# A change to a kernel

A Trainium2 kernel in raw Bass. Each change is traced through the code before it is run; then its result is given, and at the end why.

## The kernel

This version passes the check below. Parts that the changes do not touch are left out, as marked.

~~~python
from contextlib import ExitStack
import concourse.bass as bass
from concourse import mybir
P = 128
F32 = mybir.dt.float32
F32R = mybir.dt.float32r
ALU = mybir.AluOpType
ACT = mybir.ActivationFunctionType
AX_X = mybir.AxisListType.X
EPS = 1e-5
NEG = -1e30
QU, KU, VU, QC, KC, VC = range(6)
def vit_layer(nc, patches, tok_w, consts, small, w_qkv, w_out, w1, w2, out, dims):
    B, S, D, HEADS, DH, E, DFF, KP = (dims[k] for k in ("B", "S", "D", "HEADS", "DH", "E", "DFF", "KP"))
    T = B * S
    HT = T // 2
    CH = HEADS * DH // P
    CF = DFF // P
    NB = 4
    NG = B // NB
    GT = NB * S
    ROWS = P
    BLK = CH * (NB // 2)
    WIDE = BLK * S
    TT = 96
    NT = T // TT
    NCH = E * CF
    SCALE = float(DH) ** -0.5
    assert D == P and DH == 64 and S <= 64 and WIDE <= 512 and HT <= 512 and NT * TT == T and CF == 4
    with ExitStack() as ctx:
        def sb(name, shape, dt=F32):
            return ctx.enter_context(nc.sbuf_tensor(name, shape, dt))
        def sem(name):
            return ctx.enter_context(nc.semaphore(name))
        ps = ctx.enter_context(nc.psum_tensor("ps", [P, 8, 512], F32))
        patch_sb = sb("patch_sb", [P, KP, T])
        tok_w_sb = sb("tok_w_sb", [P, KP, D])
        const_sb = sb("const_sb", [P, 2 * P + 3 * S])
        small_sb = sb("small_sb", [P, 1 + 2 * E + E * CF])
# ... lines 40 to 45 left out
        w_qkv_sb = sb("w_qkv_sb", [P, 6, CH * P])
        w_qkv_hi = sb("w_qkv_hi", [P, 6, CH * P], F32R)
        w_qkv_lo = sb("w_qkv_lo", [P, 6, CH * P], F32R)
# ... lines 49 to 63 left out
        x_hi = sb("x_hi", [P, B, 64], F32R)
        x_lo = sb("x_lo", [P, B, 64], F32R)
# ... lines 66 to 92 left out
        def halves(tile, slots, start=0):
            flat = tile[:].rearrange("p a b -> p (a b)")[:, start:start + slots * T]
            return flat.rearrange("p (s h t) -> p s h t", s=slots, h=2)
        ga, gb = halves(patch_sb, 4), halves(patch_sb, 2, 4 * T)
        zb, hid = halves(w_qkv_sb, 2), halves(w_qkv_sb, 2, 2 * T)
        def split_parts(tile):
            w = tile[:].rearrange("p a b -> p (a b)")[:, T:T + 4 * P]
            return halves(tile, 1)[:, 0], w.rearrange("p (s n) -> p s n", s=2)
        xs_hi, w1_hi = split_parts(w_qkv_hi)
        xs_lo, w1_lo = split_parts(w_qkv_lo)
        w2_ring = sb("w2_ring", [P, 2, 2 * P])
        b2_sum = sb("b2_sum", [P, 1])
        b2_twice = sb("b2_twice", [P, 1])
        y = xs
        tokw_in, const_in, small_in = sem("tokw_in"), sem("const_in"), sem("small_in")
        patch_in = [sem(f"patch_in{k}") for k in range(KP)]
        qkv_in = [sem(f"qkv_in{k}") for k in range(6)]
        wout_in, w1_in, w2_in = sem("wout_in"), sem("w1_in"), sem("w2_in")
        stored = sem("stored")
        psum_clear, fills, masks_ready, xpads_ready = sem("psum_clear"), sem("fills"), sem("masks_ready"), sem("xpads_ready")
        qkv_hi_ready, qkv_split = sem("qkv_hi_ready"), sem("qkv_split")
        emb_done, res_ready = sem("emb_done"), sem("res_ready")
        cen_done, xc_ready, sq_ready, var_done, sd_ready, rstd_ready, ndiag_ready, norm_mm, xn_ready = (
            sem("cen_done"), sem("xc_ready"), sem("sq_ready"), sem("var_done"), sem("sd_ready"), sem("rstd_ready"),
            sem("ndiag_ready"), sem("norm_mm"), sem("xn_ready"))
        xhi_ready, x_split = sem("xhi_ready"), sem("x_split")
        part_done = sem("part_done")
        part_taken = [sem(f"part_taken{b}") for b in range(4)]
        look_done, sc_done, gate_done, su_done = sem("look_done"), sem("sc_done"), sem("gate_done"), sem("su_done")
        lookt_ready, look_ready, scm_ready, gate_ready = (
            sem("lookt_ready"), sem("look_ready"), sem("scm_ready"), sem("gate_ready"))
        sut_ready, su_ready, logit_ready, max_ready, shift_ready, exp_ready, sum_ready, inv_ready, prob_ready = (
            sem("sut_ready"), sem("su_ready"), sem("logit_ready"), sem("max_ready"), sem("shift_ready"),
            sem("exp_ready"), sem("sum_ready"), sem("inv_ready"), sem("prob_ready"))
        pt_done, pt_ready, pv_done, o_ready = sem("pt_done"), sem("pt_ready"), sem("pv_done"), sem("o_ready")
        proj_done = sem("proj_done")
        route_mm, route_step, route_exp, diag_ready, share_mm = (
            sem("route_mm"), sem("route_step"), sem("route_exp"), sem("diag_ready"), sem("share_mm"))
        xs_ready, xshi_ready, xs_split, ratio_ready = sem("xs_ready"), sem("xshi_ready"), sem("xs_split"), sem("ratio_ready")
        w1hi_ready, w1_split, w2_ready = sem("w1hi_ready"), sem("w1_split"), sem("w2_ready")
        up_done, down_done, zb_ready, ga_ready, gb_ready, hid_ready = (
            sem("up_done"), sem("down_done"), sem("zb_ready"), sem("ga_ready"), sem("gb_ready"),
            sem("hid_ready"))
        b2s_ready, b2_ready, y_ready = sem("b2s_ready"), sem("b2_ready"), sem("y_ready")
        ROUTE_STEPS = 12
        def pair(b, n):
            return ps[:, b:b + 2, 0:n]
        emb_ps = pair(0, HT)
        gate_ps, look_ps, sc_ps = pair(2, WIDE), pair(4, WIDE), pair(6, WIDE)
        su_ps, pt_ps, o_ps = gate_ps, look_ps, sc_ps
        attn_ps = pair(0, HT)
        HN = NT // 2
        def norm_banks(k, half):
            b = (2 + half, 4 + half, 6 + half) if k == 0 else (half, half, half)
            return ps[:, b[0], 0:HT], ps[0:TT, b[1], 0:HN], ps[:, b[2], 0:HT]
        def route_ps(half):
            return ps[0:TT, half, 0:HN * E].rearrange("p (n e) -> p n e", n=HN)
        down_ps, up_ps = pair(0, HT), (pair(2, HT), pair(4, HT))
        NQK = 5 * CH
        EARLY = 3 * CH
        def part_qk(h, k):
            return h * NQK + k + (2 if h == 1 and k >= EARLY else 0)
        def part_v(pair):
            return NQK + EARLY + pair if pair < 2 else 2 * NQK + pair
        def bank(part):
            if part > part_v(4):
                return 1
            return part % 4 if part < NQK else part % 2
        def by_vector(part):
            return part < NQK and part % 2 == 1
        def taken(eng, part):
            before = sum(bank(k) == bank(part) for k in range(part))
            eng.wait_ge(part_taken[bank(part)], before + 1)
        def bank_before(part):
            return max((k for k in range(part) if bank(k) == bank(part)), default=None)
        def split_mm(pe, dst, w, w_lo, x, x_lo, first=True, last=True):
            pe.matmul(dst, w, x, start=first, stop=False)
            pe.matmul(dst, w_lo, x, start=False, stop=False)
            return pe.matmul(dst, w, x_lo, start=False, stop=last)
        block = ctx.enter_context(nc.Block())
        @block.tensor
        def _(pe):
            def center(k, half):
                pe.wait_ge(res_ready, 2 * k + half + 1)
                pe.matmul(norm_banks(k, half)[0], centering, (h0, h1)[k][:, half], start=True, stop=True)\
                    .then_inc(cen_done, 1)
            def variance(k, half):
                pe.wait_ge(sq_ready, 2 * k + half + 1)
                for n in range(HN):
                    mm = pe.matmul(norm_banks(k, half)[1][:, n:n + 1], sq[:, half, n * TT:(n + 1) * TT],
                                   mean_w[:, 0:1], start=True, stop=True)
                mm.then_inc(var_done, 1)
            def spread_deviation(k, half):
                pe.wait_ge(ndiag_ready, 2 * k + half + 1)
                spread(norm_banks(k, half)[2], 0, half).then_inc(norm_mm, 1)
            def spread(dst, k, half):
                tiles = slice(half * HN, (half + 1) * HN)
                return pe.matmul(dst, ones[0:TT, :], diag[0:TT, k, tiles].rearrange("p n t -> p (n t)"),
                                 start=True, stop=True)
            pe.wait_ge(tokw_in, 16)
            for k in range(KP):
                pe.wait_ge(patch_in[k], 16)
                for half in range(2):
                    mm = pe.matmul(emb_ps[:, half], tok_w_sb[:, k], patch_sb[:, k, half * HT:(half + 1) * HT],
                                   start=(k == 0), stop=(k == KP - 1))
                    if k == KP - 1:
                        mm.then_inc(emb_done, 1)
            pe.wait_ge(psum_clear, 2)
            pe.wait_ge(const_in, 16)
            for half in range(2):
                center(0, half)
            pe.wait_ge(fills, 2)
            for half in range(2):
                variance(0, half)
            for half in range(2):
                spread_deviation(0, half)
            def project_qk(h, first, last):
                pe.wait_ge(x_split, h + 1)
                for k in range(first, last):
                    m, c = divmod(k, CH)
                    part = part_qk(h, k)
                    if h == 0 and c == 0:
                        pe.wait_ge(qkv_split, m + 1)
                    if bank_before(part) is not None:
                        taken(pe, bank_before(part))
                    ch, two = slice(c * P, (c + 1) * P), slice(h * B // 2, (h + 1) * B // 2)
                    split_mm(pe, ps[:, bank(part), 0:HT], w_qkv_hi[:, m, ch], w_qkv_lo[:, m, ch],
                             x_hi[:, two, 0:S], x_lo[:, two, 0:S]).then_inc(part_done, 1)
            def project_v(pair):
                part = part_v(pair)
                pe.wait_ge(qkv_split, 6)
                taken(pe, bank_before(part))
                two = slice(2 * pair, 2 * pair + 2)
                split_mm(pe, ps[:, bank(part), :], x_hi[:, two].rearrange("p b s -> p (b s)"),
                         x_lo[:, two].rearrange("p b s -> p (b s)"),
                         w_qkv_hi[:, VC], w_qkv_lo[:, VC]).then_inc(part_done, 1)
            def by_head(g, dst, a, b):
                for blk in range(BLK):
                    c, q = divmod(blk, NB // 2)
                    for hp in range(2):
                        for bp in range(2):
                            at = g * GT + (2 * q + bp) * S
                            rows = slice(64 * hp, 64 * hp + 64)
                            mm = pe.matmul(dst[64 * bp:64 * bp + S, hp, blk * S:(blk + 1) * S],
                                           qk[rows, a, c, at:at + S], qk[rows, b, c, at:at + S], start=True, stop=True)
                return mm
            def projected(g, *projections):
                for m in projections:
                    for c in range(CH):
                        taken(pe, part_qk(g // 2, m * CH + c))
            def look_scores(g):
                projected(g, QU, KU)
                if g == 1:
                    pe.wait_ge(lookt_ready, 1)
                if g >= 2:
                    pe.wait_ge(pt_ready, 2 * (g - 1))
                by_head(g, look_ps, KU, QU).then_inc(look_done, 1)
            def gate_scores(g):
                projected(g, VU, QC)
                if g == 0:
                    projected(g, KC)
                else:
                    pe.wait_ge(su_ready, g)
                by_head(g, gate_ps, VU, QC).then_inc(gate_done, 1)
            def causal_scores(g):
                projected(g, QC, KC)
                if g == 1:
                    pe.wait_ge(scm_ready, 1)
                if g >= 2:
                    pe.wait_ge(o_ready, 2 * (g - 1))
                by_head(g, sc_ps, QC, KC).then_inc(sc_done, 1)
            def gate_sums(g):
                pe.wait_ge(look_ready, g + 1)
                pe.wait_ge(gate_ready, g + 1)
                for hp in range(2):
                    for blk in range(BLK):
                        for bp in range(2):
                            rows, cols = slice(64 * bp, 64 * bp + 64), slice(blk * S, (blk + 1) * S)
                            mm = pe.matmul(su_ps[64 * bp:64 * bp + S, hp, cols], gate[rows, hp, cols],
                                           look[rows, hp, cols], start=True, stop=True)
                mm.then_inc(su_done, 1)
            def transpose_probs(g):
                if g < NG - 1:
                    pe.wait_ge(lookt_ready, g + 2)
                else:
                    pe.wait_ge(pt_ready, 2 * g)
                pe.wait_ge(prob_ready, g + 1)
                for hp in range(2):
                    for blk in range(BLK):
                        for bp in range(2):
                            rows, cols = slice(64 * bp, 64 * bp + 64), slice(blk * S, (blk + 1) * S)
                            mm = pe.matmul(pt_ps[64 * bp:64 * bp + S, hp, cols], soft[rows, g % 2, hp, cols],
                                           ident[rows, 64 * bp:64 * bp + S], start=True, stop=True)
                    mm.then_inc(pt_done, 1)
            def weighted_values(g):
                if g < NG - 1:
                    pe.wait_ge(scm_ready, g + 2)
                else:
                    pe.wait_ge(o_ready, 2 * g)
                for q in range(2):
                    taken(pe, part_v(2 * g + q))
                for hp in range(2):
                    pe.wait_ge(pt_ready, 2 * g + hp + 1)
                    for blk in range(BLK):
                        c, q = divmod(blk, NB // 2)
                        head = slice((2 * c + hp) * 64, (2 * c + hp + 1) * 64)
                        mm = pe.matmul(o_ps[64 * hp:64 * hp + 64, q, c * 2 * S:(c + 1) * 2 * S],
                                       v_sb[:, 2 * g + q, head], prob_t[:, hp, blk], start=True, stop=True)
                mm.then_inc(pv_done, 1)
            def project_out(g):
                half = g // 2
                cols = slice(g % 2 * GT, (g % 2 + 1) * GT)
                pe.wait_ge(o_ready, 2 * (g + 1))
                pe.wait_ge(wout_in, 16)
                taken(pe, part_v(B // 4) if half == 0 else part_v(B // 2 - 1))
                for c in range(CH):
                    mm = pe.matmul(attn_ps[:, half, cols], w_out_sb[:, c], o_t[:, c, g * GT:(g + 1) * GT],
                                   start=(c == 0), stop=(c == CH - 1))
                mm.then_inc(proj_done, 1)
            def route(half):
                pe.wait_ge(xn_ready, 3 + half)
                for n in range(HN):
                    at = half * HT + n * TT
                    mm = pe.matmul(route_ps(half)[:, n], xn2[:, at:at + TT], w_gate, start=True, stop=True)
                mm.then_inc(route_mm, 1)
            def spread_share(half):
                pe.wait_ge(diag_ready, 2 * half + 1)
                spread(ps[:, half, 0:HT], 0, half).then_inc(share_mm, 1)
            def spread_ratio(half):
                pe.wait_ge(diag_ready, 2 * half + 2)
                pe.wait_ge(xs_ready, half + 1)
                spread(ps[:, half, 0:HT], 1, half).then_inc(share_mm, 1)
            project_qk(0, 0, NQK)
            look_scores(0)
            project_qk(1, 0, 1)
            gate_scores(0)
            project_qk(1, 1, 2)
            causal_scores(0)
            project_qk(1, 2, 4)
            gate_sums(0)
            project_qk(1, 4, 5)
            look_scores(1)
            project_qk(1, 5, 6)
            gate_scores(1)
            project_qk(1, 6, 7)
            causal_scores(1)
            project_qk(1, 7, 9)
            gate_sums(1)
            project_qk(1, 9, 12)
# ... lines 342 to 362 left out
            project_v(5)
            variance(1, 0)
            causal_scores(3)
            project_v(6)
            gate_sums(3)
            transpose_probs(2)
            spread_deviation(1, 0)
            weighted_values(2)
            project_v(7)
            route(0)
            project_out(2)
            transpose_probs(3)
            weighted_values(3)
            spread_share(0)
            spread_ratio(0)
            project_out(3)
            center(1, 1)
            variance(1, 1)
            spread_deviation(1, 1)
            route(1)
            spread_share(1)
            spread_ratio(1)
            def up(e, c):
                n = e * CF + c
                slot, at = c // 2, slice((c % 2) * P, (c % 2 + 1) * P)
                pe.wait_ge(w1_split, 2 * e + slot + 1)
                if not (isinstance(n, int) and n < 2):
                    pe.wait_ge(zb_ready, n - 1)
                for half in range(2):
                    mm = split_mm(pe, up_ps[c % 2][:, half], w1_hi[:, slot, at], w1_lo[:, slot, at],
                                  xs_hi[:, half], xs_lo[:, half])
                mm.then_inc(up_done, 1)
            def down(e, c):
                n = e * CF + c
                slot, at = c // 2, slice((c % 2) * P, (c % 2 + 1) * P)
                first, last = isinstance(n, int) and n == 0, isinstance(n, int) and n == NCH - 1
                pe.wait_ge(w2_ready, 2 * e + slot + 1)
                pe.wait_ge(hid_ready, n + 1)
                for half in range(2):
                    mm = pe.matmul(down_ps[:, half], w2_ring[:, slot, at], hid[:, c % 2, half], start=first, stop=last)
                mm.then_inc(down_done, 1)
            pe.wait_ge(xs_split, 2)
            for c in range(CF):
# ... lines 406 to 414 left out
            for c in range(CF):
                down(E - 1, c)
        @block.scalar
        def _(act):
            nc.scalar.preload_act_table(ACT.Sqrt)
            act.wait_ge(small_in, 16)
            for half in range(2):
                act.wait_ge(emb_done, half + 1)
                nc.scalar.activation(h0[:, half], emb_ps[:, half], ACT.Identity, bias=tok_b).then_inc(res_ready, 1)
            def take_centered(k, half):
                act.wait_ge(cen_done, 2 * k + half + 1)
                nc.scalar.copy(xc[:, half], norm_banks(k, half)[0]).then_inc(xc_ready, 1)
            def deviation(k, half):
                act.wait_ge(var_done, 2 * k + half + 1)
                nc.scalar.activation(sd[0:TT, half * HN:(half + 1) * HN], norm_banks(k, half)[1], ACT.Sqrt,
                                     bias=eps[0:TT]).then_inc(sd_ready, 1)
            for half in range(2):
                take_centered(0, half)
            act.wait_ge(fills, 3)
            for half in range(2):
                deviation(0, half)
            nc.scalar.preload_act_table(ACT.Tanh)
            def take_qk(h, first, last):
                for k in range(first, last):
                    m, c = divmod(k, CH)
                    part = part_qk(h, k)
                    if by_vector(part):
                        continue
                    act.wait_ge(part_done, part + 1)
                    nc.scalar.copy(qk[:, m, c, h * HT:(h + 1) * HT], ps[:, bank(part), 0:HT])\
                        .then_inc(part_taken[bank(part)], 1)
            def take_v(pair):
                act.wait_ge(part_done, part_v(pair) + 1)
                nc.scalar.copy(v_sb[:, pair], ps[:, bank(part_v(pair)), :]).then_inc(part_taken[bank(part_v(pair))], 1)
            def lookahead(g):
                act.wait_ge(look_done, g + 1)
                if g >= 1:
                    act.wait_ge(su_done, g)
                nc.scalar.activation(look[0:ROWS], look_ps[0:ROWS], ACT.Tanh, scale=SCALE / 2)\
                    .then_inc(lookt_ready, 1)
            def gate_tanh(g):
                act.wait_ge(su_done, g + 1)
                if g >= 2:
                    act.wait_ge(pt_done, 2 * (g - 1))
                nc.scalar.activation(soft[0:ROWS, g % 2], su_ps[0:ROWS], ACT.Tanh, scale=0.5).then_inc(sut_ready, 1)
            def exponent(g):
                act.wait_ge(shift_ready, g + 1)
                nc.scalar.activation(soft[0:ROWS, g % 2], soft[0:ROWS, g % 2], ACT.Exp, scale=SCALE).then_inc(exp_ready, 1)
            def take_probs(g):
                for hp in range(2):
                    act.wait_ge(pt_done, 2 * g + hp + 1)
                    if g == 0:
                        act.wait_ge(fills, 4)
                    if g >= 1:
                        act.wait_ge(pv_done, g)
                    for bp in range(2):
                        rows = slice(64 * bp, 64 * bp + S)
                        ins = nc.scalar.copy(prob_t[rows, hp, :, bp], pt_ps[rows, hp].rearrange("p (n s) -> p n s", s=S))
                    ins.then_inc(pt_ready, 1)
            def take_o(g):
                act.wait_ge(pv_done, g + 1)
                for q in range(2):
                    at = o_t[:].rearrange("p c (g q w) -> p c g q w", g=NG, q=2)
                    nc.scalar.copy(at[:, :, g, q], o_ps[:, q].rearrange("p (c w) -> p c w", c=CH)).then_inc(o_ready, 1)
            def route_exponent(half):
                act.wait_ge(route_step, half * ROUTE_STEPS + 2)
                tiles = slice(half * HN, (half + 1) * HN)
                nc.scalar.activation(g_exp[0:TT, tiles], g_shift[0:TT, tiles], ACT.Exp).then_inc(route_exp, 1)
            def take_ratio(half):
                act.wait_ge(share_mm, 2 * half + 2)
                nc.scalar.copy(ratio[:, half], ps[:, half, 0:HT]).then_inc(ratio_ready, 1)
            take_qk(0, 0, NQK)
            lookahead(0)
            take_qk(1, 0, 4)
            gate_tanh(0)
            take_qk(1, 4, 5)
            lookahead(1)
            take_qk(1, 5, 7)
            exponent(0)
            take_qk(1, 7, 9)
            gate_tanh(1)
            take_qk(1, 9, 12)
            take_probs(0)
            take_v(0)
            take_v(1)
            take_qk(1, 12, 14)
            exponent(1)
            take_o(0)
# ... lines 503 to 515 left out
            take_v(5)
            deviation(1, 0)
            nc.scalar.preload_act_table(ACT.Tanh)
            take_v(6)
            gate_tanh(3)
            take_probs(2)
            take_o(2)
            take_v(7)
            exponent(3)
            route_exponent(0)
            nc.scalar.preload_act_table(ACT.Sqrt)
            take_probs(3)
            take_o(3)
            take_ratio(0)
            take_centered(1, 1)
            deviation(1, 1)
            nc.scalar.preload_act_table(ACT.Exp)
            route_exponent(1)
            nc.scalar.preload_act_table(ACT.Gelu)
            take_ratio(1)
            def gelu_first(n, c):
                s = c % 2
                act.wait_ge(up_done, n + 1)
                if not (isinstance(n, int) and n < 4):
                    act.wait_ge(hid_ready, n - 3)
                act.nop(nofuse=True)
                nc.scalar.activation(ga[:, c], up_ps[s], ACT.Gelu, bias=b1_sb[:, bass.ds(n, 1)]).then_inc(ga_ready, 1)
            def gelu_second(n, s):
                act.wait_ge(zb_ready, n + 1)
                if not (isinstance(n, int) and n < 2):
                    act.wait_ge(hid_ready, n - 1)
                act.nop(nofuse=True)
                nc.scalar.activation(gb[:, s], zb[:, s], ACT.Gelu, bias=b1_sb[:, bass.ds(n, 1)]).then_inc(gb_ready, 1)
            def step(n, c):
                s = c % 2
                gelu_first(n, c)
                if not (isinstance(n, int) and n < 1):
                    gelu_second(n - 1, 1 - s)
            for c in range(CF):
                step(c, c)
            with act.Fori(1, E) as e:
                for c in range(CF):
                    step(e * CF + c, c)
            gelu_second(NCH - 1, 1)
        @block.vector
        def _(dve):
            nc.vector.memset(mean_w[:], 1.0 / D).then_inc(fills, 1)
            nc.vector.memset(ones[:], 1.0).then_inc(fills, 1)
            nc.vector.memset(eps[:], EPS).then_inc(fills, 1)
            nc.vector.memset(x_hi[:, :, S:].bitcast(F32), 0.0).then_inc(xpads_ready, 1)
            nc.vector.memset(x_lo[:, :, S:].bitcast(F32), 0.0).then_inc(xpads_ready, 1)
            for above in (32, 96):
                nc.vector.memset(ps[above:above + 32, 2:8, 0:WIDE], 0.0).then_inc(psum_clear, 1)
            nc.vector.memset(prob_t[:], 0.0).then_inc(fills, 1)
            dve.wait_ge(const_in, 16)
            nc.vector.tensor_copy(
                masks[:], const_sb[:, 2 * P:].rearrange("p (k o s) -> p k o s", k=3, o=1).broadcast_to([P, 3, BLK, S]))\
                .then_inc(masks_ready, 1)
            dve.wait_ge(small_in, 16)
            nc.vector.reduce_sum(b2_sum[:], b2_sb, AX_X).then_inc(b2s_ready, 1)
            dve.wait_ge(b2s_ready, 1)
            nc.vector.tensor_scalar(b2_twice[:], b2_sum[:], 2.0, None, ALU.mult).then_inc(b2_ready, 1)
            def square(k, half):
                dve.wait_ge(xc_ready, 2 * k + half + 1)
                nc.vector.tensor_tensor(sq[:, half], xc[:, half], xc[:, half], ALU.mult).then_inc(sq_ready, 1)
            def deviation(k, half):
                tiles = slice(half * HN, (half + 1) * HN)
                dve.wait_ge(sd_ready, 2 * k + half + 1)
                nc.vector.reciprocal(rstd[0:TT, tiles], sd[0:TT, tiles]).then_inc(rstd_ready, 1)
                dve.wait_ge(rstd_ready, 2 * k + half + 1)
                spread_out(0, rstd, half).then_inc(ndiag_ready, 1)
            def normed(k, half):
                dve.wait_ge(norm_mm, 2 * k + half + 1)
                nc.vector.tensor_tensor((xn, xn2)[k][:, half * HT:(half + 1) * HT], xc[:, half],
                                        norm_banks(k, half)[2], ALU.mult).then_inc(xn_ready, 1)
            def spread_out(k, by_token, half):
                tiles, n = slice(half * HN, (half + 1) * HN), HN
                return nc.vector.tensor_tensor(
                    diag[0:TT, k, tiles],
                    ident[0:TT, 0:TT].rearrange("p (o t) -> p o t", o=1).broadcast_to([TT, n, TT]),
                    by_token[0:TT, tiles].rearrange("p (n o) -> p n o", o=1).broadcast_to([TT, n, TT]), ALU.mult)
            def split_x(h):
                images = slice(h * B // 2, (h + 1) * B // 2)
                x = xn[:, h * HT:(h + 1) * HT].rearrange("p (b s) -> p b s", s=S)
                dve.wait_ge(xn_ready, h + 1)
                nc.vector.tensor_copy(x_hi[:, images, 0:S], x).then_inc(xhi_ready, 1)
                dve.wait_ge(xhi_ready, h + 1)
                nc.vector.tensor_tensor(x_lo[:, images, 0:S], x, x_hi[:, images, 0:S].bitcast(F32), ALU.subtract)\
                    .then_inc(x_split, 1)
            for half in range(2):
                square(0, half)
            for half in range(2):
                deviation(0, half)
            for half in range(2):
                normed(0, half)
                split_x(half)
            def take_qk():
                for part in filter(by_vector, range(NQK)):
                    m, c = divmod(part, CH)
                    dve.wait_ge(part_done, part + 1)
                    nc.vector.tensor_copy(qk[:, m, c, 0:HT], ps[:, bank(part), 0:HT])\
                        .then_inc(part_taken[bank(part)], 1)
            def over(mask):
                return mask.rearrange("p (o w) -> p o w", o=1).broadcast_to([ROWS, 2, WIDE])
            def wide(rows):
                return rows[0:ROWS].rearrange("p (n o) -> p n o", o=1).broadcast_to([ROWS, 2 * BLK, S])
            def soft_blocks(g):
                return soft[0:ROWS, g % 2].rearrange("p h (n s) -> p (h n) s", s=S)
            def mask_look(g):
                dve.wait_ge(lookt_ready, g + 1)
                nc.vector.scalar_tensor_tensor(look[0:ROWS], look[0:ROWS], 1.0, over(look_mask), ALU.add, ALU.mult)\
                    .then_inc(look_ready, 1)
            def mask_scores(g):
                dve.wait_ge(sc_done, g + 1)
                if g >= 1:
                    dve.wait_ge(logit_ready, g)
                nc.vector.tensor_tensor(sc_m[0:ROWS], sc_ps[0:ROWS], over(causal_mask), ALU.add)\
                    .then_inc(scm_ready, 1)
            def mask_gate(g):
                dve.wait_ge(gate_done, g + 1)
                if g >= 1:
                    dve.wait_ge(su_done, g)
                nc.vector.tensor_tensor(gate[0:ROWS], gate_ps[0:ROWS], over(gate_mask), ALU.mult)\
                    .then_inc(gate_ready, 1)
            def logits(g):
# ... lines 641 to 649 left out
                dve.wait_ge(max_ready, g + 1)
                nc.vector.tensor_tensor(soft_blocks(g), soft_blocks(g), wide(row_max), ALU.subtract)\
                    .then_inc(shift_ready, 1)
            def normalise(g):
                dve.wait_ge(exp_ready, g + 1)
                nc.vector.tensor_reduce(row_sum[0:ROWS], soft_blocks(g), AX_X, ALU.add).then_inc(sum_ready, 1)
                dve.wait_ge(sum_ready, g + 1)
                nc.vector.reciprocal(row_inv[0:ROWS], row_sum[0:ROWS]).then_inc(inv_ready, 1)
                dve.wait_ge(inv_ready, g + 1)
                nc.vector.tensor_tensor(soft_blocks(g), soft_blocks(g), wide(row_inv), ALU.mult).then_inc(prob_ready, 1)
            take_qk()
            dve.wait_ge(masks_ready, 1)
            mask_look(0)
            mask_gate(0)
            mask_scores(0)
            def residual(half):
                dve.wait_ge(proj_done, 2 * half + 2)
                nc.vector.tensor_tensor(h1[:, half], attn_ps[:, half], h0[:, half], ALU.add).then_inc(res_ready, 1)
            steps = 0
            def done(ins):
                nonlocal steps
                steps += 1
                ins.then_inc(route_step, 1)
                dve.wait_ge(route_step, steps)
            def over_experts(v):
                return v.rearrange("p (n o) -> p n o", o=1).broadcast_to([TT, HN, E])
            def of_half(tile, half):
                return tile[0:TT, half * HN:(half + 1) * HN]
            def router_logits(half):
                dve.wait_ge(route_mm, half + 1)
                done(nc.vector.tensor_reduce(of_half(g_max, half), route_ps(half), AX_X, ALU.max))
                done(nc.vector.tensor_tensor(of_half(g_shift, half), route_ps(half), over_experts(of_half(g_max, half)),
                                             ALU.subtract))
# ... lines 683 to 702 left out
            def first_share(half):
                dve.wait_ge(share_mm, 2 * half + 1)
                nc.vector.tensor_tensor(xs[:, half], xn2[:, half * HT:(half + 1) * HT], ps[:, half, 0:HT], ALU.mult)\
                    .then_inc(xs_ready, 1)
                dve.wait_ge(xs_ready, half + 1)
                nc.vector.tensor_copy(xs_hi[:, half], xs[:, half]).then_inc(xshi_ready, 1)
                dve.wait_ge(xshi_ready, half + 1)
                nc.vector.tensor_tensor(xs_lo[:, half], xs[:, half], xs_hi[:, half].bitcast(F32), ALU.subtract)\
                    .then_inc(xs_split, 1)
# ... lines 712 to 739 left out
            def second_share(n, s):
                dve.wait_ge(ga_ready, n + 1)
                if not (isinstance(n, int) and n < 2):
                    dve.wait_ge(gb_ready, n - 1)
                nc.vector.tensor_tensor(zb[:, s], up_ps[s], ratio, ALU.mult).then_inc(zb_ready, 1)
            def hidden_sum(n, c):
                s = c % 2
                dve.wait_ge(gb_ready, n + 1)
                if not (isinstance(n, int) and n < 2):
                    dve.wait_ge(down_done, n - 1)
                nc.vector.tensor_tensor(hid[:, s], ga[:, c], gb[:, s], ALU.add).then_inc(hid_ready, 1)
            def step(n, c):
                s = c % 2
                second_share(n, s)
                if not (isinstance(n, int) and n < 1):
                    hidden_sum(n - 1, (c - 1) % CF)
# ... lines 756 to 762 left out
            dve.wait_ge(down_done, NCH)
            for half in range(2):
                nc.vector.scalar_tensor_tensor(y[:, half], down_ps[:, half], b2_twice[:, 0:1], h1[:, half],
                                               ALU.add, ALU.add).then_inc(y_ready, 1)
        @block.gpsimd
        def _(pool):
            for m in range(6):
                pool.wait_ge(qkv_in[m], 16)
                nc.gpsimd.tensor_scalar(w_qkv_hi[:, m], w_qkv_sb[:, m], 1.0, 0.0, ALU.mult, ALU.add)\
                    .then_inc(qkv_hi_ready, 1)
                pool.wait_ge(qkv_hi_ready, m + 1)
                nc.gpsimd.tensor_tensor(w_qkv_lo[:, m], w_qkv_sb[:, m], w_qkv_hi[:, m].bitcast(F32), ALU.subtract)\
                    .then_inc(qkv_split, 1)
            def split_w1(e, slot):
                h = 2 * e + slot
                src = w1_sb[:, bass.ds(h * 2 * P, 2 * P)]
                if not (isinstance(h, int) and h < 2):
                    pool.wait_ge(up_done, 2 * h - 2)
                nc.gpsimd.tensor_copy(w1_hi[:, slot], src).then_inc(w1hi_ready, 1)
                pool.wait_ge(w1hi_ready, h + 1)
                pool.nop(nofuse=True)
                nc.gpsimd.tensor_tensor(w1_lo[:, slot], src, w1_hi[:, slot].bitcast(F32), ALU.subtract)\
                    .then_inc(w1_split, 1)
            def take_w2(e, slot):
                h = 2 * e + slot
                if not (isinstance(h, int) and h < 2):
                    pool.wait_ge(down_done, 2 * h - 2)
                pool.nop(nofuse=True)
                nc.gpsimd.tensor_copy(w2_ring[:, slot], w2_sb[:, bass.ds(h * 2 * P, 2 * P)]).then_inc(w2_ready, 1)
            pool.wait_ge(w1_in, 16)
            pool.wait_ge(w2_in, 16)
            pool.wait_ge(part_done, 2 * NQK + B // 2)
            for slot in range(2):
                split_w1(0, slot)
            for slot in range(2):
                take_w2(0, slot)
            for slot in range(2):
                split_w1(1, slot)
            with pool.Fori(1, E - 1) as e:
                for slot in range(2):
                    take_w2(e, slot)
                    split_w1(e + 1, slot)
            for slot in range(2):
                take_w2(E - 1, slot)
        @block.sync
        def _(sp):
            sp.dma_start(tok_w_sb[:], tok_w).then_inc(tokw_in, 16)
            for k in range(KP):
                sp.dma_start(patch_sb[:, k], patches[:, k]).then_inc(patch_in[k], 16)
                if k == 0:
                    sp.dma_start(small_sb[:], small).then_inc(small_in, 16)
                if k == 2:
                    sp.dma_start(const_sb[:], consts).then_inc(const_in, 16)
            for m in range(6):
                sp.dma_start(w_qkv_sb[:, m], w_qkv[m]).then_inc(qkv_in[m], 16)
            sp.dma_start(w_out_sb[:], w_out).then_inc(wout_in, 16)
            sp.dma_start(w1_sb[:].rearrange("p (e f) -> p e f", e=E), w1).then_inc(w1_in, 16)
            sp.dma_start(w2_sb[:], w2).then_inc(w2_in, 16)
            for half in range(2):
                sp.wait_ge(y_ready, half + 1)
                sp.dma_start(out[:, half * HT:(half + 1) * HT], y[:, half]).then_inc(stored, 16)
            sp.wait_ge(stored, 32)
def constants(S):
    import numpy as np
    row, col = np.arange(S)[:, None], np.arange(S)[None, :]
    scale = np.float32(64) ** -0.5
    masks = np.zeros((P, 3, S), np.float32)
    for base in (0, 64):
        masks[base:base + S, 0] = np.where(row <= col, scale, 0)
        masks[base:base + S, 1] = np.where(row > col, 0.5, 0)
        masks[base:base + S, 2] = np.where(col <= row, 0, NEG)
    center = np.eye(P) - 1.0 / P
    return np.concatenate([center, np.eye(P), masks.reshape(P, 3 * S)], axis=1).astype(np.float32)
def kernel(**inputs):
# ... lines 837 to 840 left out
    B, C, H, W = x.shape
    pz = 16
    D = inputs["L0_tok_w"].shape[0]
    hp, wp = H // pz, W // pz
    S = hp * wp
    E, _, DFF = inputs["L0_ffn_W1"].shape
    K = C * pz * pz
    KP = K // P
    HD = inputs["L0_attn_w_q_u"].shape[1]
    dims = dict(B=B, S=S, D=D, HEADS=HD // 64, DH=64, E=E, DFF=DFF, KP=KP)
    def a(name):
        return np.asarray(inputs[name])
    patches = x.reshape(B, C, hp, pz, wp, pz).transpose(1, 3, 5, 0, 2, 4).reshape(KP, P, B * S).transpose(1, 0, 2)
    tok_w = a("L0_tok_w").T.reshape(KP, P, D).transpose(1, 0, 2)
    small = np.concatenate([a("L0_tok_b").reshape(P, 1), a("L0_ffn_b2").T, a("L0_ffn_Wg"),
                            a("L0_ffn_b1").reshape(E * DFF // P, P).T], axis=1)
# ... lines 857 to 866 left out
    ap = {k: nc.dram_tensor(k, v.shape, mybir.dt.from_np(v.dtype), kind="ExternalInput").ap() for k, v in arrays.items()}
    out = nc.dram_tensor("out", (D, B * S), F32, kind="ExternalOutput").ap()
# ... lines 869 to 874 left out
~~~

## The check

Each version is built for the chip and then run in the instruction-level simulator with its race detector on. The run must end, and the outputs must be finite and agree with the reference within bounds. A version can fail by a data race, a semaphore race, a deadlock, NaN or inf, wrong values, a read of memory that it has not written, or a refusal by the build. The simulator fills memory that was never written with NaN and refuses most reads of bytes that still belong to an earlier tile.

## Change 1, to the kernel above

~~~diff
--- before.py
+++ after.py
@@ -105,12 +105,13 @@
         b2_twice = sb("b2_twice", [P, 1])
         y = xs
         tokw_in, const_in, small_in = sem("tokw_in"), sem("const_in"), sem("small_in")
-        patch_in = [sem(f"patch_in{k}") for k in range(KP)]
+        patch_in = [[sem(f"patch_in{half}_{k}") for k in range(KP // 2)] for half in range(2)]
         qkv_in = [sem(f"qkv_in{k}") for k in range(6)]
         wout_in, w1_in, w2_in = sem("wout_in"), sem("w1_in"), sem("w2_in")
         stored = sem("stored")
-        psum_clear, fills, masks_ready, xpads_ready = sem("psum_clear"), sem("fills"), sem("masks_ready"), sem("xpads_ready")
+        psum_clear, fills, masks_ready, zeros_ready = sem("psum_clear"), sem("fills"), sem("masks_ready"), sem("zeros_ready")
         qkv_hi_ready, qkv_split = sem("qkv_hi_ready"), sem("qkv_split")
+        first_hi_ready, first_split = sem("first_hi_ready"), sem("first_split")
         emb_done, res_ready = sem("emb_done"), sem("res_ready")
         cen_done, xc_ready, sq_ready, var_done, sd_ready, rstd_ready, ndiag_ready, norm_mm, xn_ready = (
             sem("cen_done"), sem("xc_ready"), sem("sq_ready"), sem("var_done"), sem("sd_ready"), sem("rstd_ready"),
@@ -134,17 +135,18 @@
             sem("up_done"), sem("down_done"), sem("zb_ready"), sem("ga_ready"), sem("gb_ready"),
             sem("hid_ready"))
         b2s_ready, b2_ready, y_ready = sem("b2s_ready"), sem("b2_ready"), sem("y_ready")
+        WARMUPS = 12
         ROUTE_STEPS = 12
         def pair(b, n):
             return ps[:, b:b + 2, 0:n]
-        emb_ps = pair(0, HT)
+        emb_ps = pair(4, HT)
         gate_ps, look_ps, sc_ps = pair(2, WIDE), pair(4, WIDE), pair(6, WIDE)
         su_ps, pt_ps, o_ps = gate_ps, look_ps, sc_ps
         attn_ps = pair(0, HT)
         HN = NT // 2
         def norm_banks(k, half):
-            b = (2 + half, 4 + half, 6 + half) if k == 0 else (half, half, half)
-            return ps[:, b[0], 0:HT], ps[0:TT, b[1], 0:HN], ps[:, b[2], 0:HT]
+            b = (6, 0)[k] + half
+            return ps[:, b, 0:HT], ps[0:TT, b, 0:HN], ps[:, b, 0:HT]
         def route_ps(half):
             return ps[0:TT, half, 0:HN * E].rearrange("p (n e) -> p n e", n=HN)
         down_ps, up_ps = pair(0, HT), (pair(2, HT), pair(4, HT))
@@ -158,6 +160,7 @@
             if part > part_v(4):
                 return 1
             return part % 4 if part < NQK else part % 2
+        EARLY_M = 2
         def by_vector(part):
             return part < NQK and part % 2 == 1
         def taken(eng, part):
@@ -189,30 +192,24 @@
                 tiles = slice(half * HN, (half + 1) * HN)
                 return pe.matmul(dst, ones[0:TT, :], diag[0:TT, k, tiles].rearrange("p n t -> p (n t)"),
                                  start=True, stop=True)
-            pe.wait_ge(tokw_in, 16)
-            for k in range(KP):
-                pe.wait_ge(patch_in[k], 16)
-                for half in range(2):
+            def embed(half, first, last):
+                for k in range(2 * first, 2 * last):
+                    if k % 2 == 0:
+                        pe.wait_ge(patch_in[half][k // 2], 16)
                     mm = pe.matmul(emb_ps[:, half], tok_w_sb[:, k], patch_sb[:, k, half * HT:(half + 1) * HT],
                                    start=(k == 0), stop=(k == KP - 1))
-                    if k == KP - 1:
-                        mm.then_inc(emb_done, 1)
-            pe.wait_ge(psum_clear, 2)
-            pe.wait_ge(const_in, 16)
-            for half in range(2):
-                center(0, half)
-            pe.wait_ge(fills, 2)
-            for half in range(2):
-                variance(0, half)
-            for half in range(2):
-                spread_deviation(0, half)
+                if last == KP // 2:
+                    mm.then_inc(emb_done, 1)
             def project_qk(h, first, last):
                 pe.wait_ge(x_split, h + 1)
                 for k in range(first, last):
                     m, c = divmod(k, CH)
                     part = part_qk(h, k)
                     if h == 0 and c == 0:
-                        pe.wait_ge(qkv_split, m + 1)
+                        if m < EARLY_M:
+                            pe.wait_ge(first_split, m + 1)
+                        else:
+                            pe.wait_ge(qkv_split, m - EARLY_M + 1)
                     if bank_before(part) is not None:
                         taken(pe, bank_before(part))
                     ch, two = slice(c * P, (c + 1) * P), slice(h * B // 2, (h + 1) * B // 2)
@@ -220,7 +217,7 @@
                              x_hi[:, two, 0:S], x_lo[:, two, 0:S]).then_inc(part_done, 1)
             def project_v(pair):
                 part = part_v(pair)
-                pe.wait_ge(qkv_split, 6)
+                pe.wait_ge(qkv_split, 6 - EARLY_M)
                 taken(pe, bank_before(part))
                 two = slice(2 * pair, 2 * pair + 2)
                 split_mm(pe, ps[:, bank(part), :], x_hi[:, two].rearrange("p b s -> p (b s)"),
@@ -322,7 +319,27 @@
                 pe.wait_ge(diag_ready, 2 * half + 2)
                 pe.wait_ge(xs_ready, half + 1)
                 spread(ps[:, half, 0:HT], 1, half).then_inc(share_mm, 1)
-            project_qk(0, 0, NQK)
+            pe.wait_ge(zeros_ready, 1)
+            for _ in range(WARMUPS):
+                pe.matmul(ps[:, 7, :], x_hi[:, 0:2].rearrange("p b s -> p (b s)"),
+                          x_hi[:, 0:8].rearrange("p b s -> p (b s)"), start=True, stop=True)
+            pe.wait_ge(tokw_in, 16)
+            embed(0, 0, 3)
+            embed(1, 0, 1)
+            pe.wait_ge(psum_clear, 2)
+            pe.wait_ge(const_in, 16)
+            center(0, 0)
+            embed(1, 1, 2)
+            pe.wait_ge(fills, 2)
+            variance(0, 0)
+            embed(1, 2, 3)
+            spread_deviation(0, 0)
+            center(0, 1)
+            project_qk(0, 0, 2)
+            variance(0, 1)
+            project_qk(0, 2, 4)
+            spread_deviation(0, 1)
+            project_qk(0, 4, NQK)
             look_scores(0)
             project_qk(1, 0, 1)
             gate_scores(0)
@@ -374,9 +391,9 @@
             transpose_probs(3)
             weighted_values(3)
             spread_share(0)
-            spread_ratio(0)
             project_out(3)
             center(1, 1)
+            spread_ratio(0)
             variance(1, 1)
             spread_deviation(1, 1)
             route(1)
@@ -418,7 +435,7 @@
         def _(act):
             nc.scalar.preload_act_table(ACT.Sqrt)
             act.wait_ge(small_in, 16)
-            for half in range(2):
+            def take_embedded(half):
                 act.wait_ge(emb_done, half + 1)
                 nc.scalar.activation(h0[:, half], emb_ps[:, half], ACT.Identity, bias=tok_b).then_inc(res_ready, 1)
             def take_centered(k, half):
@@ -428,12 +445,6 @@
                 act.wait_ge(var_done, 2 * k + half + 1)
                 nc.scalar.activation(sd[0:TT, half * HN:(half + 1) * HN], norm_banks(k, half)[1], ACT.Sqrt,
                                      bias=eps[0:TT]).then_inc(sd_ready, 1)
-            for half in range(2):
-                take_centered(0, half)
-            act.wait_ge(fills, 3)
-            for half in range(2):
-                deviation(0, half)
-            nc.scalar.preload_act_table(ACT.Tanh)
             def take_qk(h, first, last):
                 for k in range(first, last):
                     m, c = divmod(k, CH)
@@ -483,7 +494,16 @@
             def take_ratio(half):
                 act.wait_ge(share_mm, 2 * half + 2)
                 nc.scalar.copy(ratio[:, half], ps[:, half, 0:HT]).then_inc(ratio_ready, 1)
-            take_qk(0, 0, NQK)
+            take_embedded(0)
+            take_centered(0, 0)
+            act.wait_ge(fills, 3)
+            deviation(0, 0)
+            take_embedded(1)
+            take_centered(0, 1)
+            take_qk(0, 0, 2)
+            deviation(0, 1)
+            nc.scalar.preload_act_table(ACT.Tanh)
+            take_qk(0, 2, NQK)
             lookahead(0)
             take_qk(1, 0, 4)
             gate_tanh(0)
@@ -526,8 +546,8 @@
             nc.scalar.preload_act_table(ACT.Sqrt)
             take_probs(3)
             take_o(3)
+            take_centered(1, 1)
             take_ratio(0)
-            take_centered(1, 1)
             deviation(1, 1)
             nc.scalar.preload_act_table(ACT.Exp)
             route_exponent(1)
@@ -559,11 +579,11 @@
             gelu_second(NCH - 1, 1)
         @block.vector
         def _(dve):
+            nc.vector.memset(x_hi[:].bitcast(F32), 0.0).then_inc(zeros_ready, 1)
             nc.vector.memset(mean_w[:], 1.0 / D).then_inc(fills, 1)
             nc.vector.memset(ones[:], 1.0).then_inc(fills, 1)
             nc.vector.memset(eps[:], EPS).then_inc(fills, 1)
-            nc.vector.memset(x_hi[:, :, S:].bitcast(F32), 0.0).then_inc(xpads_ready, 1)
-            nc.vector.memset(x_lo[:, :, S:].bitcast(F32), 0.0).then_inc(xpads_ready, 1)
+            nc.vector.memset(x_lo[:].bitcast(F32), 0.0).then_inc(zeros_ready, 1)
             for above in (32, 96):
                 nc.vector.memset(ps[above:above + 32, 2:8, 0:WIDE], 0.0).then_inc(psum_clear, 1)
             nc.vector.memset(prob_t[:], 0.0).then_inc(fills, 1)
@@ -602,15 +622,8 @@
                 dve.wait_ge(xhi_ready, h + 1)
                 nc.vector.tensor_tensor(x_lo[:, images, 0:S], x, x_hi[:, images, 0:S].bitcast(F32), ALU.subtract)\
                     .then_inc(x_split, 1)
-            for half in range(2):
-                square(0, half)
-            for half in range(2):
-                deviation(0, half)
-            for half in range(2):
-                normed(0, half)
-                split_x(half)
-            def take_qk():
-                for part in filter(by_vector, range(NQK)):
+            def take_qk(first, last):
+                for part in filter(by_vector, range(first, last)):
                     m, c = divmod(part, CH)
                     dve.wait_ge(part_done, part + 1)
                     nc.vector.tensor_copy(qk[:, m, c, 0:HT], ps[:, bank(part), 0:HT])\
@@ -657,7 +670,23 @@
                 nc.vector.reciprocal(row_inv[0:ROWS], row_sum[0:ROWS]).then_inc(inv_ready, 1)
                 dve.wait_ge(inv_ready, g + 1)
                 nc.vector.tensor_tensor(soft_blocks(g), soft_blocks(g), wide(row_inv), ALU.mult).then_inc(prob_ready, 1)
-            take_qk()
+            for m in range(EARLY_M):
+                dve.wait_ge(qkv_in[m], 16)
+                nc.vector.tensor_copy(w_qkv_hi[:, m], w_qkv_sb[:, m]).then_inc(first_hi_ready, 1)
+                dve.wait_ge(first_hi_ready, m + 1)
+                nc.vector.tensor_tensor(w_qkv_lo[:, m], w_qkv_sb[:, m], w_qkv_hi[:, m].bitcast(F32), ALU.subtract)\
+                    .then_inc(first_split, 1)
+            square(0, 0)
+            deviation(0, 0)
+            normed(0, 0)
+            split_x(0)
+            square(0, 1)
+            take_qk(0, 2)
+            deviation(0, 1)
+            take_qk(2, 4)
+            normed(0, 1)
+            split_x(1)
+            take_qk(4, NQK)
             dve.wait_ge(masks_ready, 1)
             mask_look(0)
             mask_gate(0)
@@ -766,11 +795,11 @@
                                                ALU.add, ALU.add).then_inc(y_ready, 1)
         @block.gpsimd
         def _(pool):
-            for m in range(6):
+            for m in range(EARLY_M, 6):
                 pool.wait_ge(qkv_in[m], 16)
                 nc.gpsimd.tensor_scalar(w_qkv_hi[:, m], w_qkv_sb[:, m], 1.0, 0.0, ALU.mult, ALU.add)\
                     .then_inc(qkv_hi_ready, 1)
-                pool.wait_ge(qkv_hi_ready, m + 1)
+                pool.wait_ge(qkv_hi_ready, m - EARLY_M + 1)
                 nc.gpsimd.tensor_tensor(w_qkv_lo[:, m], w_qkv_sb[:, m], w_qkv_hi[:, m].bitcast(F32), ALU.subtract)\
                     .then_inc(qkv_split, 1)
             def split_w1(e, slot):
@@ -807,14 +836,23 @@
         @block.sync
         def _(sp):
             sp.dma_start(tok_w_sb[:], tok_w).then_inc(tokw_in, 16)
-            for k in range(KP):
-                sp.dma_start(patch_sb[:, k], patches[:, k]).then_inc(patch_in[k], 16)
-                if k == 0:
-                    sp.dma_start(small_sb[:], small).then_inc(small_in, 16)
-                if k == 2:
-                    sp.dma_start(const_sb[:], consts).then_inc(const_in, 16)
-            for m in range(6):
+            def load_patches(half, k):
+                cols = slice(half * HT, (half + 1) * HT)
+                sp.dma_start(patch_sb[:, 2 * k:2 * k + 2, cols], patches[:, 2 * k:2 * k + 2, cols])\
+                    .then_inc(patch_in[half][k], 16)
+            def load_qkv(m):
                 sp.dma_start(w_qkv_sb[:, m], w_qkv[m]).then_inc(qkv_in[m], 16)
+            for k in range(KP // 2):
+                load_patches(0, k)
+            sp.dma_start(small_sb[:], small).then_inc(small_in, 16)
+            sp.dma_start(const_sb[:], consts).then_inc(const_in, 16)
+            load_qkv(0)
+            load_patches(1, 0)
+            load_qkv(1)
+            for k in range(1, KP // 2):
+                load_patches(1, k)
+            for m in range(2, 6):
+                load_qkv(m)
             sp.dma_start(w_out_sb[:], w_out).then_inc(wout_in, 16)
             sp.dma_start(w1_sb[:].rearrange("p (e f) -> p e f", e=E), w1).then_inc(w1_in, 16)
             sp.dma_start(w2_sb[:], w2).then_inc(w2_in, 16)
~~~

### Trace

1. Hunks in order.
- Semaphores: `patch_in` becomes 2 x KP//2. `xpads_ready` becomes `zeros_ready`. `first_hi_ready` and `first_split` are new.
- PSUM: `emb_ps` moves from banks 0-1 to 4-5. `norm_banks(0, half)` collapses to bank 6+half.
- `EARLY_M = 2`; `WARMUPS = 12`.
- PE: `embed(half, first, last)`. The old prologue, with its early `psum_clear`, `const_in` and `fills` waits, is removed and re-issued later. Split waits become `first_split` or `qkv_split` minus 2.
- PE: 12 warm-up matmuls go into bank 7, followed by an interleaved prologue; `spread_ratio(0)` moves after `center(1, 1)`.
- ACT: the prologue is interleaved; `take_centered(1, 1)` now precedes `take_ratio(0)`.
- DVE: whole-tile memsets of `x_hi` and `x_lo`, early weight splits, interleaved prologue, `take_qk(first, last)`.
- Pool splits m = 2..5. SP loads patches by half.

2. Sizes. `project_v(7)` with two images a pair gives B = 16. `embed(0, 0, 3)` must reach `last == KP // 2`, so KP = 6. The V output of CH*128 columns fills a 512-column bank, so CH = 4, NQK = 20, BLK = 8, and WIDE = HT = 8S. S is not printed; T = 16S must be a multiple of 96.

3. Patch loads. `load_patches(half, k)` brings slices 2k and 2k+1 for one half on their own semaphore. `embed(0, 0, 3)` waits at k = 0, 2, 4 on `patch_in[0][0..2]`, each at 16. For half 1, the ranges 0-1, 2-3 and 4-5 wait on `patch_in[1][0..2]`. Every semaphore has one DMA, and 16 is its full count. `emb_done` rises after each half's k = 5, with half 0 first. Closed.

4. Warm-up operands: are they written first? PE has `pe.wait_ge(zeros_ready, 1)`, and DVE's first instruction is the memset of all of `x_hi` with `.then_inc(zeros_ready, 1)`. The value 1 can only come from that one, because the `x_lo` memset follows in a strict FIFO. Stationary is 2*64 = 128 columns and moving is 8*64 = 512, so the output is `ps[:, 7, :]`, one bank on all 128 partitions. The operands are legal and initialised.

5. Who else touches bank 7 then? DVE continues after the `x_hi` memset with `mean_w`, `ones`, `eps`, `x_lo`, then `nc.vector.memset(ps[above:above + 32, 2:8, 0:WIDE], 0.0)` for above = 32 and 96. The slice 2:8 covers banks 2..7. PE writes bank 7, columns 0-511, partitions 0-127. The overlap is partitions 32-63 and 96-127, columns 0..WIDE-1. Does a wait order the two? PE holds only `zeros_ready >= 1`, which rises before the PSUM memsets are issued. DVE has no wait before them, and the warm-ups carry no increment. The first PE `psum_clear` wait stands after `embed(1, 0, 1)`. Nothing orders them in either direction.

6. Could timing keep them apart? The `x_hi` memset ends, then small memsets and the 1024-element `x_lo` memset take about 1 us at 0.96 GHz. Twelve cold 512-column matmuls take about 427 ns each, about 5 us in all. The PSUM memsets therefore fall inside the warm-ups. The Trainium skill's PSUM page says two different engines on one bank and quadrant at once is a collision, and that colliding writes are mostly dropped. Even without timing overlap there is no ordering.

7. The same question for banks 4 and 5. `embed(0, 0, 3)` accumulates into bank 4 and `embed(1, 0, 1)` into bank 5, both ahead of `pe.wait_ge(psum_clear, 2)`. Their prior waits are `zeros_ready`, `tokw_in` and `patch_in`, and none follows the memset. In the old version `emb_ps` was banks 0-1, outside 2:8, and `center` came after the `psum_clear` wait. The move exposes partial sums to a zeroing that can land between k steps. This is a second unordered pair. A late DMA would hide the value damage, but supplies no ordering with DVE.

8. Weight splits. DVE writes m = 0, 1 of `w_qkv_hi/lo` after `qkv_in[m]`; its hi-to-lo read waits `first_hi_ready`, m+1. PE waits `first_split` m+1 at k = 0 and 4. Pool's m = 2..5 count `qkv_hi_ready` 1..4, and PE waits `qkv_split` 1 at m = 2, 3 at m = 4; `project_v` waits 4. Counts agree. Slices are disjoint.

9. Bank reuse in the norm. Bank 6 holds center, variance and spread of half 0. `variance` waits `sq_ready`, which follows `xc_ready`, after ACT's read. `spread_deviation` waits `ndiag_ready`, which follows `sd_ready`. Closed. Projection parts use banks 0-3, and the bank 2-3 memsets precede them through `psum_clear`.

10. Interleaving deadlock? PE `project_qk(0, 0, 2)` needs `x_split` 1. DVE reaches `split_x(0)` using `norm_mm` 1, already issued. `variance(0, 1)` needs `square(0, 1)`, before DVE's `take_qk(0, 2)`. `spread_deviation(0, 1)` needs ACT's `deviation(0, 1)`, behind part 0's copy, whose matmul is earlier. Part 4 needs part 0 taken, part 5 part 1. No cycle shows.

11. Late reorder. `center(1, 1)` writes bank 1 and needs residual(1) after `project_out(3)`; ACT's swap matches. `spread_ratio(0)` writes bank 0 and waits `xs_ready` 1. The DVE order is in lines left out, so it is not judged.

12. `x_hi` rewrite by `split_x(0)`: it depends on `xn_ready`, which follows PE matmuls issued after the warm-ups, and matmuls complete in program order. Closed.

13. Weighing. The warm-ups against the DVE clearing of bank 7 are unordered on every schedule and come earliest; the bank 4-5 pair follows. Wrong sums could result, but the race detector should meet the conflicting PSUM writes first. The forecast is a data race.

Verdict before the run: it fails with a data race (chance of passing: 4 in 100).

### Result

The version failed with a data race.

~~~text
PsumBankConflict: PSUM bank conflict (core 0): PE WRITE(ps) and the earlier DVE WRITE(ps) both use PSUM bank 7, partitions 32-63, and nothing orders them: the earlier instruction is DVE instruction #6 and engine PE is only synchronized with DVE instructions through #1.
Prior Instruction I-1718 : DVE Memset out=[dt.float32@ps_set+132096:[[4096, 32], [512, 6], [1, 288]]] mode=Const constant=0  update:S[psum_clear]++1
Current Instruction I-53 :  PE Matmult wait:S[zeros_ready]>=1 out=[dt.float32@ps_set+3584:[[4096, 128], [1, 512]]] in=[dt.float32r@x_hi_set:[[1024, 128], [1, 512]], dt.float32r@x_hi_set:[[1024, 128], [1, 128]]] start_tensor_calc=True stop_tensor_calc=True tile_size=(128, 128) tile_position=(0, 0) 
~~~

## Trying a fix

Step 5 found it: DVE instruction #6 is the clear of partitions 32-63, banks 2-7, while `zeros_ready` orders PE only through #1 before a bank 7 warm-up. Step 7's pair needs a wait before `embed`; bank 0, outside `2:8`, frees the warm-ups without delaying them.

~~~diff
--- before.py
+++ after.py
@@ -322,10 +322,10 @@
             pe.wait_ge(zeros_ready, 1)
             for _ in range(WARMUPS):
-                pe.matmul(ps[:, 7, :], x_hi[:, 0:2].rearrange("p b s -> p (b s)"),
+                pe.matmul(ps[:, 0, :], x_hi[:, 0:2].rearrange("p b s -> p (b s)"),
                           x_hi[:, 0:8].rearrange("p b s -> p (b s)"), start=True, stop=True)
             pe.wait_ge(tokw_in, 16)
+            pe.wait_ge(psum_clear, 2)
             embed(0, 0, 3)
             embed(1, 0, 1)
-            pe.wait_ge(psum_clear, 2)
             pe.wait_ge(const_in, 16)
             center(0, 0)
~~~

The warm-ups share no bank with the clears, and both clears finish before `embed` writes banks 4 and 5. Bank 0 is next written by part 0 with `start=True` on the same engine. DVE waits for nothing before its clears, so no cycle arises. No count changes. The remaining risk is a hidden fault in the reordered prologue or in the move of `spread_ratio(0)`, whose DVE order is left out. Chance of passing: 86 in 100.

The patched version passed the check.

The pass confirms that the check finds no conflict left on these banks and that the reordered prologue and the move of `spread_ratio(0)` end with agreeing values; the patched version was not run on a chip. No run tested either edit, or that move, alone. The patch cures the fault: the warm-ups keep their early start, while `embed(0, 0, 3)` gives up its possible overlap with the two clears.

## Why change 1 failed

Two engines that use one PSUM bank and quadrant must be ordered by a wait; the rule is from the message and the Trainium skill's PSUM page. Before the change, `emb_ps` lay in banks 0-1, outside the clears, and PE's first write inside them, `center(0, 0)`, stood behind `pe.wait_ge(psum_clear, 2)`. The change put the warm-ups on bank 7 and `embed` on banks 4-5, with the warm-ups, `embed(0, 0, 3)` and `embed(1, 0, 1)` ahead of that wait. By that page, accesses that meet on a chip raise `PSUM_COLLISION`, and the run ends with status 1004, even though these warm-ups multiply only zeros.

The trace in hindsight. The forecast of a data race was right, and step 5 decided it. Step 6 is an estimate of timing, which the verdict does not need. The second pair of step 7, banks 4 and 5 under `embed`, was never reported by a run, which stopped at the first conflict; the code shows it unordered, and the patched version closes it with the earlier `psum_clear` wait. The width of 288 columns gives S = 36, which step 2 left open. Step 11 leaves the reorder of `spread_ratio(0)` unjudged because of left-out lines; the patched version keeps it and passes.

To carry over. When PE work is moved ahead of a wait or onto other PSUM banks, list what every other engine reads or writes in those banks and quadrants, DVE clears included, and check that waits order each such access before or after the PE work. Where clears come first, the count that PE waits for must be reached only once the last overlapping clear has finished.
